# A change to a kernel

A Trainium2 kernel in Tile. Each change is traced through the code before it is run; then its result is given, and at the end why.

## The inputs

From the reference program:

~~~python
kernel_name = 'mk_conv_preact_d4_conv_nchw256_f1c7cb'
~~~

The reference program's inputs, by name, type and shape:

~~~text
x: float32 [4, 256, 56, 56]
L0_conv_reduce_w: float32 [64, 256]
L0_conv_reduce_b: float32 [64]
L0_conv_span_w: float32 [784, 64]
L0_conv_span_b: float32 [784]
L1_conv_w1: float32 [256, 256, 3, 3]
L1_conv_g1: float32 [256]
L1_conv_b1: float32 [256]
L1_conv_rm1: float32 [256]
L1_conv_rv1: float32 [256]
L1_conv_w2: float32 [256, 256, 3, 3]
L1_conv_g2: float32 [256]
L1_conv_b2: float32 [256]
L1_conv_rm2: float32 [256]
L1_conv_rv2: float32 [256]
L2_conv_w1: float32 [64, 256]
L2_conv_bn1_gamma: float32 [64]
L2_conv_bn1_beta: float32 [64]
L2_conv_bn1_mean: float32 [64]
L2_conv_bn1_var: float32 [64]
L2_conv_w2: float32 [784, 64]
L2_conv_b2: float32 [784]
L2_conv_bn2_gamma: float32 [256]
L2_conv_bn2_beta: float32 [256]
L2_conv_bn2_mean: float32 [256]
L2_conv_bn2_var: float32 [256]
L3_conv_W: float32 [256, 256]
L3_conv_b: float32 [256]
~~~

## The kernel

This version passes the check below. Parts that the changes do not touch are left out, as marked.

~~~python
from contextlib import ExitStack
import numpy as np
import concourse.bass as bass
import concourse.tile as tile
from concourse import mybir
from concourse._compat import with_exitstack
from concourse.masks import make_identity
F32 = mybir.dt.float32
AF = mybir.ActivationFunctionType
ALU = mybir.AluOpType
PSUM = bass.MemoryType.PSUM
DRAM = bass.MemoryType.DRAM
P = 128
B, C, H, W = 4, 256, 56, 56
NB = C // P
HW = H * W
PAD = 3
HP, WP = H + 2 * PAD, W + 2 * PAD
R = 64
G, GC = 16, 16
GB = P // GC
KK = 7
CR = 8
NCHUNK = H // CR
GN_EPS = 1e-5
BN_EPS = 1e-5
TY, TX = 3, 8
QY, QX = TY + KK - 1, TX + KK - 1
Q = QY * QX
NTY, NTX = -(-H // TY), W // TX
# ... lines 31 to 41 left out
WT, WPOS = W // 4, 6
CV_ROWS = 20
C1_ROWS = [(0, 20), (20, 38), (38, 56)]
C2_ROWS = [(0, 16), (16, 36), (36, 56)]
ST_ROWS = 4
(L1_G1, L1_B1, L1_M1, L1_V1, L1_G2, L1_B2, L1_M2, L1_V2, L2_G, L2_B, L2_M, L2_V, L3_B) = range(13)
(L0_RB, L2_G1, L2_B1, L2_M1, L2_V1) = range(5)
def run(g):
    for _ in g:
        pass
# ... lines 52 to 71 left out
):
    nc = tc.nc
    const = ctx.enter_context(tc.tile_pool(name="const", bufs=1))
    small = ctx.enter_context(tc.tile_pool(name="small", bufs=3))
# ... lines 76 to 113 left out
    bn = {}
    def batch_norms():
# ... lines 116 to 124 left out
        s1, t1 = bn_fold("bn1", by_channel, L1_G1, L1_B1, L1_M1, L1_V1, NB)
        s2, t2 = bn_fold("bn2", by_channel, L1_G2, L1_B2, L1_M2, L1_V2, NB)
# ... lines 127 to 133 left out
        bn.update(par=par_of, s1=s1, t1=t1, s2=s2, t2=t2, s3=s3, t3=t3, s4=s4_of, t4=t4)
    norm_sb = const.tile([P, 4, B, 2, NB], F32, name="norm_sb")
    norms = [[[norm_sb[:, i, b, k, :] for k in range(2)] for b in range(B)] for i in range(4)]
    def new_sums(n, pool, bufs=2):
        return pool.tile([P, n, 6], F32, name="st", bufs=bufs)
    def norm_steps(st, one_bank, layer, b, cb):
        rstd, shift = (t[:, cb : cb + 1] for t in norms[layer][b])
        mv = small.tile([P, 2], F32, name="mv")
        nc.vector.bn_aggr(mv, st)
        yield
        ps = one_bank()
        nc.tensor.matmul(ps[:, 0:1], gavg_sb, mv[:, 0:1], start=True, stop=True)
        yield
        gm = small.tile([P, 1], F32, name="gm")
        nc.vector.tensor_copy(gm, ps[:, 0:1])
        d = small.tile([P, 1], F32, name="d")
        nc.vector.tensor_sub(d, mv[:, 0:1], gm)
        nc.vector.tensor_mul(d, d, d)
        nc.vector.tensor_add(d, d, mv[:, 1:2])
        yield
        ps = one_bank()
        nc.tensor.matmul(ps[:, 0:1], gavg_sb, d, start=True, stop=True)
        yield
        rsqrt_eps(rstd, ps[:, 0:1], GN_EPS)
        yield
        nc.vector.scalar_tensor_tensor(shift, gm, -1.0, rstd, ALU.mult, ALU.mult)
        yield
    def mark():
        return len(nc.cur_bb.bb.instructions)
    def in_order(since):
        last = {}
        for i in nc.cur_bb.bb.instructions[since:]:
            if i.engine in last:
                tc.add_manual_dep(
                    i,
                    last[i.engine].name,
                    mybir.DependencyInfo(mybir.DependencyClass.NoSync, mybir.DependencyReason.DATA),
                    reason="program order",
                )
            last[i.engine] = i
    def field(t):
        return t[:, ZF : ZF + KK * QX].rearrange("p (y x) -> p y x", x=QX)[:, :, :KK]
    def involution_layer(layer, xin, xout, red, span, sb):
        with ExitStack() as es:
            wpool = es.enter_context(tc.tile_pool(name="iw", bufs=1))
            big = es.enter_context(tc.tile_pool(name="ibig", bufs=1))
            work = es.enter_context(tc.tile_pool(name="iwork", bufs=2))
            banks = es.enter_context(tc.tile_pool(name="banks", bufs=4, space=PSUM))
            def two_banks():
                return banks.tile([P, 2, 512], F32, name="ps")
            def one_bank():
                return two_banks()[:, 0, :]
            xs_of = {}
            def load(b, cb, parts=1):
                t = big.tile([P, HW], F32, name="xs", bufs=3)
                xs_of[b, cb] = t
                n = NCHUNK // parts
                for j in range(0, NCHUNK, n):
                    at = slice(j * CR * W, min(j + n, NCHUNK) * CR * W)
                    nc.sync.dma_start(t[:, at], xin[b][cb][:, at])
# ... lines 194 to 200 left out
            def make_tables(z_sb, zb_sb, span, sb, scratch, eng):
# ... lines 202 to 229 left out
                pair = two_banks()
# ... lines 231 to 246 left out
            def sums(b, cb):
# ... lines 248 to 252 left out
            sums_of = {}
            units = [(b, cb) for b in range(B) for cb in range(NB)]
            columns = [(b, cb, tx) for b, cb in units for tx in range(NTX)]
# ... lines 256 to 258 left out
            def next_strip():
# ... lines 260 to 262 left out
                rstd, shift = (t[:, cb : cb + 1] for t in norms[layer][b])
                st = strip_sb
                strips.append(st)
                lo, hi = max(0, tx * TX - PAD), min(W, tx * TX + TX + PAD)
                at = lo - (tx * TX - PAD)
# ... lines 268 to 280 left out
            def next_windows():
# ... lines 282 to 286 left out
                ps = two_banks().rearrange("p i n -> p (i n)")
# ... lines 288 to 291 left out
                for j in range(1, TY):
                    cut = TY * QX * j
                    at = window(j)
                    nc.sync.dma_start(xw[: Q - cut, at : at + n, :], xw[cut:Q, 0:n, :])
                    eng = nc.sync if layer == 2 or j == 1 else nc.gpsimd
                    eng.dma_start(xw[Q - cut : Q, at : at + n, :], xw[:cut, 1 : 1 + n, :])
            h_of = {}
            def bottleneck(b):
                rstd, shift = norms[layer][b]
# ... lines 301 to 307 left out
                ps = one_bank()
# ... lines 309 to 322 left out
                for j in range(NH):
                    rows = min(ROWS_H, H - j * ROWS_H)
                    ps = one_bank()
# ... lines 326 to 342 left out
            def tap_matrices(b, cb, hooks):
                hp = h_of[b]
                kt = big.tile([Q, GB, TP // PB, NT, PB], F32, name="kt")
                for n in range(GB // 2 * TP // PB):
                    gp, pb = divmod(n, TP // PB)
                    ps = two_banks()
# ... lines 349 to 360 left out
                    if n % 4 == 1:
                        for i in range(2):
                            for k in range(PB):
                                nc.scalar.activation(
# ... lines 365 to 367 left out
                                    bias=zb_sb[:, cb * GB + g0 + i, p0 + k : p0 + k + 1],
# ... lines 369 to 381 left out
            def apply(b, cb, kt, tx, xw):
                img = xs_of[b, cb].rearrange("p (h w) -> p h w", w=W)
                y0 = 0
                for ng, tys, nty, rows in O_PARTS:
                    pair = two_banks()
# ... lines 387 to 403 left out
                    part = un.rearrange("p (i n) -> p i n", i=nb)
# ... lines 405 to 433 left out
            def gx_tile():
                return work.tile([P, CR * W], F32, name="gx", bufs=3)
# ... lines 436 to 439 left out
                    xs_of[None] = big.tile([P, HW], F32, name="xs", bufs=3)
                return xs_of[None][:, at : at + n]
            def channel_mean(b, cb):
                xs = xs_of[b, cb]
                rstd, shift = norms[3][b]
                if cb == 0:
                    first_of[b] = small.tile([P, NB], F32, name="first")
# ... lines 447 to 460 left out
                ps = one_bank()
                pair = two_banks()
                for j in range(4):
                    at = slice(32 * j, 32 * j + 32)
                    nc.tensor.matmul(ps[at, 0:1], by[1], one, start=True, stop=True)
                for j in range(NCHUNK):
                    at = slice(32 * (j % 4), 32 * (j % 4) + 32)
                    nc.tensor.matmul(
                        pair[at, j // 4, : CR * W], by[0], xs[:, j * CR * W : (j + 1) * CR * W], start=True, stop=True
                    )
                add = small.tile([P, 1], F32, name="add")
                nc.vector.tensor_copy(add, ps[:, 0:1])
                for k in range(2):
                    n = min(4, NCHUNK - 4 * k)
                    ms = dead(b, cb, (2 * cb + k) * CR * W, CR * W)
                    nc.scalar.activation(
                        ms[: 32 * n], pair[: 32 * n, k, : CR * W], AF.Identity, bias=add[: 32 * n]
                    )
                    nc.sync.dma_start(m_dram[b][cb][4 * k : 4 * k + n], ms[0 : 32 * n : 32])
                nc.sync.dma_start(m2_of[cb], m_dram[b][cb].rearrange("j (r w) -> (j r) w", w=W))
                yield
            def gate_factors(b):
                w3_sb = [dead(b, 1, 4 * CR * W + ci * C, C) for ci in range(NB)]
                for ci in range(NB):
                    nc.sync.dma_start(w3_sb[ci], w3[ci * P : (ci + 1) * P])
                cf = small.tile([P, NB], F32, name="cf")
                cf_of[b] = cf
                yield
                for co in range(NB):
                    ps = one_bank()
                    for ci in range(NB):
                        nc.tensor.matmul(
                            ps[:, 0:1],
                            w3_sb[ci][:, co * P : (co + 1) * P],
                            first_of[b][:, ci : ci + 1],
                            start=(ci == 0),
                            stop=(ci == NB - 1),
                        )
                    nc.scalar.activation(
                        cf[:, co : co + 1], ps[:, 0:1], AF.Sigmoid, bias=cp[:, co, L3_B : L3_B + 1]
                    )
                yield
                ps = one_bank()
                for i in range(2):
                    at = slice(i * R, i * R + W)
                    for cb in range(NB):
                        nc.tensor.matmul(
                            ps[at, :H],
                            m2_of[cb],
                            cs_sb[:, i * H : (i + 1) * H],
# ... lines 511 to 513 left out
                yield
                for i in range(2):
                    at = slice(i * R, i * R + W)
                    nc.vector.tensor_copy(half[at], ps[at, :H])
                yield
                ps = one_bank()
                nc.tensor.matmul(ps[:H, :W], half, cs2_sb, start=True, stop=True)
                scale = small.tile([P, NB], F32, name="gscale")
                bias = small.tile([P, NB], F32, name="gbias")
                nc.vector.tensor_mul(scale, cf, norms[3][b][0])
                nc.vector.tensor_scalar_add(scale, scale, 1.0)
                nc.vector.tensor_mul(bias, cf, norms[3][b][1])
                gate_of[b] = scale, bias
                yield
                sf = small.tile([H, W], F32, name="sf", bufs=1)
                nc.vector.tensor_copy(sf, ps[:H, :W])
                nc.sync.dma_start(sf_dram[b].rearrange("j (r w) -> (j r) w", w=W), sf)
                yield
            sf_of, gate_of = {}, {}
            def gate_chunk(b, j, cb):
                rstd, shift = norms[3][b]
                at = slice(j * CR * W, (j + 1) * CR * W)
                if cb == 0:
                    sf_of[b] = work.tile([P, CR * W], F32, name="sfb", bufs=2)
                    nc.gpsimd.dma_start(sf_of[b], sf_dram[b][j : j + 1].to_broadcast([P, CR * W]))
                sf = sf_of[b]
                xs = gx_tile()
                nc.gpsimd.dma_start(xs, xout[b][cb][:, at])
                yield
                xn = work.tile([P, CR * W], F32, name="gn", bufs=1)
                nc.gpsimd.tensor_scalar(
                    xn, xs, rstd[:, cb : cb + 1], shift[:, cb : cb + 1], ALU.mult, ALU.add
                )
                scale, bias = (t[:, cb : cb + 1] for t in gate_of[b])
                nc.gpsimd.tensor_scalar(xs, xs, scale, bias, ALU.mult, ALU.add)
                nc.gpsimd.tensor_tensor(xn, xn, sf, ALU.mult)
                nc.gpsimd.tensor_tensor(xs, xs, xn, ALU.add)
                nc.gpsimd.dma_start(ov[b, cb][:, at], xs)
                yield
            def last_gates(b):
                rstd, shift = norms[3][b]
                for j in range(NCHUNK):
                    at = slice(j * CR * W, (j + 1) * CR * W)
                    sf = one_bank()[:, : CR * W]
# ... lines 558 to 566 left out
                    for cb in range(NB):
                        xs = xs_of[b, cb][:, at]
                        xn = gx_tile()
                        nc.scalar.activation(
                            xn, xs, AF.Identity, bias=shift[:, cb : cb + 1], scale=rstd[:, cb : cb + 1]
                        )
                        nc.vector.scalar_tensor_tensor(xn, sf, cf_of[b][:, cb : cb + 1], xn, ALU.add, ALU.mult)
                        eng = nc.vector if cb == 1 else nc.gpsimd
                        eng.tensor_tensor(xs, xs, xn, ALU.add)
                        (nc.sync if cb == 1 else nc.gpsimd).dma_start(ov[b, cb][:, at], xs)
            def step(g):
                return lambda: next(g, None)
            def place(hooks, g, at):
                for n in at:
                    hooks.setdefault(n, []).append(step(g))
            def norm_of(layer, b, cb, st):
                return norm_steps(st, one_bank, layer, b, cb)
            hooks0 = {}
            if layer == 0:
                for cb in range(NB):
                    run(sums(0, cb))
                    run(norm_of(0, 0, cb, sums_of[0, cb]))
                scratch = big.tile([P, HW], F32, name="xs", bufs=3)
                run(bottleneck(0))
                run(make_tables(z_sb, zb_sb, span, sb, scratch, nc.scalar))
                batch_norms()
                n0 = NB * KK * KK * GB + KK * KK + ZN
                z2 = scratch[:, n0 : n0 + G // 2 * ZN].rearrange("p (g z) -> p g z", g=G // 2)
                n0 += G // 2 * ZN
                zb2 = scratch[:Q, n0 : n0 + G * TP].rearrange("p (g t) -> p g t", g=G)
                tables2 = make_tables(z2, zb2, span2, sb2, scratch, nc.sync)
# ... lines 598 to 600 left out
                since = mark()
                place(hooks0, tables2, (3, 14, 21))
                hooks0.setdefault(22, []).append(save)
            else:
                since = mark()
                nc.scalar.dma_start(z_sb, z2_dram)
                nc.scalar.dma_start(zb_sb, zb2_dram)
                run(bottleneck(0))
            next_strip()
            for i in range(NXW):
                hooks0.setdefault(2 + 5 * i, []).extend((next_windows, next_strip))
            def last_column(sums):
                return lambda: sums(NTX - 1)
            def load_step(b, cb):
                return lambda: load(b, cb)
            chunks, begun = [], [0, 0]
            def advance(i):
                def go():
                    if begun[i] < len(chunks):
                        next(chunks[begun[i]], None)
# ... lines 621 to 624 left out
            for u, (b, cb) in enumerate(units):
                hooks = hooks0 if u == 0 else {}
                if prev is not None:
                    pb, pc, st, last_sums = prev
                    hooks.setdefault(1, []).append(last_column(last_sums))
                    place(hooks, norm_of(layer + 1, pb, pc, st), (2, 6, 7, 11, 12, 13))
                    if layer == 2:
                        place(hooks, channel_mean(pb, pc), (13, 17))
                        if pc == 1:
                            place(hooks, gate_factors(pb), (17, 24, 27, 28, 30, 31))
                    if layer == 2 and cb == 1 and b > 0:
                        for n in (16, 22, 28):
                            hooks.setdefault(n, []).extend((next_gate, next_load))
                if b + 1 < B:
                    n = (23 if u == 0 else 16) if layer == 0 else (26, 21)[cb]
                    hooks.setdefault(n, []).append(load_step(b + 1, cb))
                if layer == 0 and cb == 1 and b + 1 < B:
                    place(hooks, norm_of(0, b + 1, 0, sums_of[b + 1, 0]), (15, 19, 20, 24, 25, 26))
                kt = tap_matrices(b, cb, hooks)
                early = [[] for _ in range(NTX)]
                late = [[] for _ in range(NTX)]
                if b + 1 < B:
                    if layer == 0:
                        g = sums(b + 1, cb)
                        if cb == 0:
                            for tx in range(NTX):
                                late[tx].append(step(g))
                        else:
                            late[0] += [step(g)] * 4
                            late[1] += [step(g)] * 4
                            def norm_last():
                                yield from norm_of(0, b + 1, 1, sums_of[b + 1, 1])
                            g = norm_last()
                            late[1].append(step(g))
                            late[2] += [step(g)] * 2
                            late[3] += [step(g)] * 3
                            g = bottleneck(b + 1)
                            late[3].append(step(g))
                            late[4] += [step(g)] * 4
                            late[5] += [step(g)] * 3
                            early[6] += [step(g)] * 2
                    elif cb == 1:
                        g = bottleneck(b + 1)
                        late[0].append(step(g))
                        late[1] += [step(g)] * 2
                        for tx in range(2, 6):
                            late[tx].append(step(g))
                        early[6] += [step(g)] * 2
# ... lines 673 to 675 left out
                        late[1] += [next_load, next_load]
                    for tx in range(2, NTX) if cb == 0 else range(NTX - 1):
                        late[tx] += [next_gate, next_load]
                st = new_sums(NTX, work, 3)
                img = xs_of[b, cb].rearrange("p (h w) -> p h w", w=W)
                def column_sums(tx, st=st, img=img):
                    nc.vector.bn_stats(st[:, tx, :], img[:, :, tx * TX : (tx + 1) * TX])
                for tx in range(NTX):
                    for f in early[tx]:
                        f()
                    apply(b, cb, kt, tx, xws[u * NTX + tx])
                    next_windows()
                    next_strip()
                    if tx > 0:
                        column_sums(tx - 1)
                    for f in late[tx]:
                        f()
                if layer == 0 or b + 1 < B:
                    (nc.gpsimd if layer == 0 else nc.sync).dma_start(xout[b][cb], xs_of[b, cb])
                prev = b, cb, st, column_sums
            b, cb, st, last_sums = prev
            last_sums(NTX - 1)
            run(norm_of(layer + 1, b, cb, st))
            if layer == 2:
                factors = gate_factors(b)
                run(channel_mean(b, cb))
                for _ in range(4):
                    next(factors)
                last_gates(b)
            in_order(since)
    def conv_layer(xin, xout):
# ... lines 707 to 742 stand in the diff
            ph2 = wpool.tile([P, 4, NB, H + 2, WT + 1], F32, name="ph2")
            nc.gpsimd.memset(ph2[:, 0, :, :, 0:1], 0.0)
            nc.gpsimd.memset(ph2[:, 1, :, :, WT : WT + 1], 0.0)
# ... lines 746 to 902 stand in the diff
def _layout(inputs):
    f = {k: np.asarray(v) for k, v in inputs.items()}
    def span(w):
        w = w.reshape(NB, GB, KK * KK, R).transpose(0, 3, 2, 1)
        return w.reshape(NB * R, KK * KK, GB)
    def span_bias(b):
        return np.repeat(b.reshape(G, KK * KK), GC, axis=0)
    def conv(w):
        return w.transpose(1, 2, 3, 0).reshape(C, 9, C)
    cpar = [f[f"L1_conv_{n}"] for n in ("g1", "b1", "rm1", "rv1", "g2", "b2", "rm2", "rv2")]
    cpar += [f[f"L2_conv_bn2_{n}"] for n in ("gamma", "beta", "mean", "var")]
    cpar += [f["L3_conv_b"]]
    rpar = [f["L0_conv_reduce_b"]]
    rpar += [f[f"L2_conv_bn1_{n}"] for n in ("gamma", "beta", "mean", "var")]
    n = np.arange(H)
    angle = 2.0 * np.pi * ((n[:, None] * n[None, :]) % H) / H
    cos, sin = np.cos(angle), np.sin(angle)
    cs2 = np.zeros((P, W))
    cs2[:W] = cos
    cs2[R : R + W] = -sin
    arrays = {
        "x": f["x"],
        "red0": f["L0_conv_reduce_w"].T,
        "red2": f["L2_conv_w1"].T,
        "span0": span(f["L0_conv_span_w"]),
        "span2": span(f["L2_conv_w2"]),
        "sb0": span_bias(f["L0_conv_span_b"]),
        "sb2": span_bias(f["L2_conv_b2"]),
        "wc1": conv(f["L1_conv_w1"]),
        "wc2": conv(f["L1_conv_w2"]),
# ... lines 933 to 939 left out
    return {k: np.ascontiguousarray(v) for k, v in arrays.items()}
def kernel(**inputs):
    import concourse.bacc as _bacc
    from concourse.bass_utils import run_bass_kernel_spmd as _run
    nc = _bacc.Bacc("TRN2", target_bir_lowering=False, num_devices=1)
    arrays, args = {}, []
    for name, a in _layout(inputs).items():
        arrays[f"in_{name}_dram"] = a
        args.append(
            nc.dram_tensor(f"in_{name}_dram", a.shape, mybir.dt.from_np(a.dtype), kind="ExternalInput").ap()
        )
    args.append(nc.dram_tensor("out_0_dram", (B, C, H, W), F32, kind="ExternalOutput").ap())
# ... lines 952 to 955 left out
~~~

## The check

Each version is built for the chip and then run in the instruction-level simulator with its race detector on. The run must end, and the outputs must be finite and agree with the reference within bounds. A version can fail by a data race, a semaphore race, a deadlock, NaN or inf, wrong values, a read of memory that it has not written, or a refusal by the build. The simulator fills memory that was never written with NaN and refuses most reads of bytes that still belong to an earlier tile. Tile gives a tile its slot at its first write; tiles of one tag take their slots in the order in which the code first writes them, while other ready work may be reordered; a deadlock over slots is found when the kernel is built.

## Change 1, to the kernel above

~~~diff
--- before.py
+++ after.py
@@ -707,36 +707,44 @@
         with ExitStack() as es:
             wpool = es.enter_context(tc.tile_pool(name="cw", bufs=1))
             work = es.enter_context(tc.tile_pool(name="cwork", bufs=2))
-            mm_ps = es.enter_context(tc.tile_pool(name="cmm_ps", bufs=6, space=PSUM))
-            gn_ps = es.enter_context(tc.tile_pool(name="cgn_ps", bufs=2, space=PSUM))
+            mm_ps = es.enter_context(tc.tile_pool(name="cmm_ps", bufs=8, space=PSUM))
             def one_bank():
-                return gn_ps.tile([P, 512], F32, name="gn")
-            xb_of = {}
-            def load(b):
-                xb_of[b] = work.tile([P, NB, HW], F32, name="xb", bufs=1)
-                y0 = 0
-                for _, y1 in C1_ROWS:
-                    y1 = min(H, y1 + 1)
-                    for cb in range(NB):
-                        nc.sync.dma_start(xb_of[b][:, cb, y0 * W : y1 * W], xin[b][cb][:, y0 * W : y1 * W])
-                    y0 = y1
-            u_sb = [wpool.tile([P, NB, 3, WPOS, C], F32, name=f"u{i}_sb") for i in range(2)]
-            def weights(i):
-                u, wc = u_sb[i], (wc1, wc2)[i]
+                return mm_ps.tile([P, 512], F32, name="mm")
+            tt, stt = nc.vector.tensor_tensor, nc.vector.scalar_tensor_tensor
+            ptt = nc.gpsimd.tensor_tensor
+            u1_sb = wpool.tile([P, NB, 4, WPOS, C], F32, name="u1_sb")
+            u2_sb = wpool.tile([P, NB, 3, WPOS, C], F32, name="u2_sb")
+            def new_xr():
+                return work.tile([P, CV_ROWS * W], F32, name="xr")
+            def row_weights(u, wc):
+                ws = []
                 for ci in range(NB):
                     w = wc[ci * P : (ci + 1) * P].rearrange("c (y x) n -> c y x n", y=3)
-                    w1 = work.tile([P, 3, C], F32, name="w1")
-                    nc.scalar.dma_start(u[:, ci, :, 0, :], w[:, :, 0, :])
-                    nc.scalar.dma_start(u[:, ci, :, 5, :], w[:, :, 2, :])
+                    w1 = new_xr()[:, : 3 * C].rearrange("p (y n) -> p y n", y=3)
+                    nc.scalar.dma_start(u[:, ci, :3, 0, :], w[:, :, 0, :])
+                    nc.scalar.dma_start(u[:, ci, :3, 5, :], w[:, :, 2, :])
                     nc.scalar.dma_start(w1, w[:, :, 1, :])
-                    w0, w2 = u[:, ci, :, 0, :], u[:, ci, :, 5, :]
-                    u1, u2, u3, u4 = (u[:, ci, :, k, :] for k in range(1, 5))
-                    nc.vector.tensor_tensor(u2, w0, w2, ALU.add)
-                    nc.vector.tensor_tensor(u1, u2, w1, ALU.add)
-                    nc.vector.tensor_tensor(u2, u2, w1, ALU.subtract)
-                    nc.vector.scalar_tensor_tensor(u4, w2, 4.0, w0, ALU.mult, ALU.add)
-                    nc.vector.scalar_tensor_tensor(u3, w1, 2.0, u4, ALU.mult, ALU.add)
-                    nc.vector.scalar_tensor_tensor(u4, w1, -2.0, u4, ALU.mult, ALU.add)
+                    ws.append((w1, *(u[:, ci, :3, k, :] for k in range(WPOS))))
+                yield
+                for w1, w0, u1, u2, u3, u4, w2 in ws:
+                    tt(u2, w0, w2, ALU.add)
+                    tt(u1, u2, w1, ALU.add)
+                    tt(u2, u2, w1, ALU.subtract)
+                    yield
+                for w1, w0, u1, u2, u3, u4, w2 in ws:
+                    stt(u4, w2, 4.0, w0, ALU.mult, ALU.add)
+                    stt(u3, w1, 2.0, u4, ALU.mult, ALU.add)
+                    stt(u4, w1, -2.0, u4, ALU.mult, ALU.add)
+                    yield
+            def y_tile(k):
+                return work.tile([P, NB * CV_ROWS * WT], F32, name=f"y{k}", bufs=1)
+            def column_weights(ci, ks, eng, scratch):
+                at = slice(ks[0], ks[1] + 1, ks[1] - ks[0])
+                w0, w1, w2, w3_ = (u1_sb[:, ci, y, at, :] for y in range(4))
+                s = y_tile(scratch)[:, : 2 * C].rearrange("p (k n) -> p k n", k=2)
+                eng.tensor_tensor(s, w0, w2, ALU.add)
+                eng.tensor_tensor(w3_, s, w1, ALU.subtract)
+                eng.tensor_tensor(w1, s, w1, ALU.add)
             ph1 = wpool.tile([P, 4, CV_ROWS + 2, WT + 1], F32, name="ph1")
             nc.gpsimd.memset(ph1[:, 0, :, 0:1], 0.0)
             nc.gpsimd.memset(ph1[:, 1, :, WT : WT + 1], 0.0)
@@ -746,157 +754,362 @@
             for j in range(4):
                 for y in (0, H + 1):
                     nc.gpsimd.memset(ph2[:, j, :, y, :], 0.0)
-            norm_of = {}
-            def norm(b):
+            scale_of = {}
+            def scales(b):
                 rstd, shift = norms[1][b]
-                shift2 = small.tile([P, NB], F32, name="shift2")
-                nc.vector.tensor_add(shift2, shift, bn["t2"])
-                norm_of[b] = rstd, shift, shift2
+                t = small.tile([P, 3, NB], F32, name="cscale")
+                nc.vector.tensor_add(t[:, 0, :], shift, bn["t2"])
+                nc.vector.reciprocal(t[:, 1, :], rstd)
+                nc.vector.tensor_mul(t[:, 1, :], t[:, 1, :], bn["s2"])
+                nc.vector.tensor_scalar_mul(t[:, 2, :], t[:, 1, :], 1.0 / 6)
+                scale_of[b] = t
+            s1_6 = wpool.tile([P, NB], F32, name="s1_6")
+            nc.vector.tensor_scalar_mul(s1_6, bn["s1"], 1.0 / 6)
+            n_chunks = 3 * B
+            xb_of, v_of, v2_of, xr_of = {}, {}, {}, {}
+            def rows1(i):
+                y0, y1 = C1_ROWS[i % 3]
+                return y0, y1, max(0, y0 - 1), min(H, y1 + 1)
+            def load(i, ci):
+                _, _, lo, hi = rows1(i)
+                xb = work.tile([P, (CV_ROWS + 2) * W], F32, name="xb", bufs=1)
+                xb_of[i, ci] = xb
+                nc.sync.dma_start(xb[:, : (hi - lo) * W], xin[i // 3][ci][:, lo * W : hi * W])
+            def load_residual(i, co):
+                y0, y1 = C2_ROWS[i % 3]
+                xr = new_xr()
+                xr_of[i, co] = xr
+                nc.sync.dma_start(xr[:, : (y1 - y0) * W], xin[i // 3][co][:, y0 * W : y1 * W])
+            def phases(i, ci):
+                y0, y1, lo, hi = rows1(i)
+                n, r0 = y1 - y0 + 2, lo - (y0 - 1)
+                rstd, shift = norms[1][i // 3]
+                if y0 == 0:
+                    nc.vector.memset(ph1[:, :, 0, :], 0.0)
+                if y1 == H:
+                    nc.vector.memset(ph1[:, :, n - 1, :], 0.0)
+                xr = xb_of[i, ci][:, : (hi - lo) * W].rearrange("p (r t j) -> p j r t", t=WT, j=4)
+                for j in range(4):
+                    q, t0 = (j + 1) % 4, (j + 1) // 4
+                    nc.scalar.activation(
+                        ph1[:, q, r0 : r0 + hi - lo, t0 : t0 + WT],
+                        xr[:, j],
+                        AF.Identity,
+                        bias=shift[:, ci : ci + 1],
+                        scale=rstd[:, ci : ci + 1],
+                    )
+                    yield
             def transform(v, ci, ph, n):
                 d = [ph[:, j, :, :WT] for j in range(4)] + [ph[:, j, :, 1:] for j in range(2)]
                 vs = [v[:, k, ci, : n * WT].rearrange("p (r t) -> p r t", t=WT) for k in range(WPOS)]
+                ptt(vs[0], d[0], d[2], ALU.subtract)
+                ptt(vs[5], d[5], d[3], ALU.subtract)
+                yield
                 tmp = [work.tile([P, CV_ROWS + 2, WT], F32, name=f"d{k}", bufs=1) for k in range(3)]
                 a, c, e = (t[:, :n] for t in tmp)
-                tt, stt = nc.vector.tensor_tensor, nc.vector.scalar_tensor_tensor
                 stt(a, d[2], -4.0, d[4], ALU.mult, ALU.add)
+                yield
                 stt(c, d[1], -4.0, d[3], ALU.mult, ALU.add)
+                yield
                 tt(vs[1], a, c, ALU.add)
+                yield
                 tt(vs[2], a, c, ALU.subtract)
+                yield
                 tt(c, d[4], d[2], ALU.subtract)
+                yield
                 tt(e, d[3], d[1], ALU.subtract)
+                yield
                 stt(vs[3], e, 2.0, c, ALU.mult, ALU.add)
+                yield
                 stt(vs[4], e, -2.0, c, ALU.mult, ALU.add)
-                tt(a, d[0], d[2], ALU.subtract)
-                stt(vs[0], c, 0.25, a, ALU.mult, ALU.add)
-                tt(a, d[5], d[3], ALU.subtract)
-                stt(vs[5], e, -4.0, a, ALU.mult, ALU.add)
-            def new_v():
-                return work.tile([P, WPOS, NB, (CV_ROWS + 2) * WT], F32, name="v")
-            def input1(b, i):
-                y0, y1 = C1_ROWS[i]
+                yield
+                stt(vs[0], c, 0.25, vs[0], ALU.mult, ALU.add)
+                yield
+                stt(vs[5], e, -4.0, vs[5], ALU.mult, ALU.add)
+                yield
+            def new_v(key):
+                v_of[key] = work.tile([P, WPOS, NB, (CV_ROWS + 2) * WT], F32, name="v")
+                return v_of[key]
+            def input1(i, ci):
+                y0, y1, _, _ = rows1(i)
                 n = y1 - y0 + 2
-                lo, hi = max(0, y0 - 1), min(H, y1 + 1)
-                rstd, shift, _ = norm_of[b]
-                v = new_v()
+                v = new_v((1, i)) if ci == 0 else v_of[1, i]
+                yield from transform(v, ci, ph1[:, :, :n, :], n)
+            def input2(i, ci):
+                y0, y1 = C2_ROWS[i % 3]
+                v = new_v((2, i)) if ci == 0 else v_of[2, i]
+                yield from transform(v, ci, ph2[:, :, ci, y0 : y1 + 2, :], y1 - y0 + 2)
+            def columns(i, k):
+                y0, y1, _, _ = rows1(i)
+                m = (y1 - y0) // 2
+                v = v_of[1, i][:, k]
+                top, bottom = (
+                    v[:, :, r * WT : (r + 2 * m) * WT].rearrange("p c (r e t) -> p c e r t", e=2, t=WT) for r in (0, 2)
+                )
+                d = [top[:, :, 0], top[:, :, 1], bottom[:, :, 0], bottom[:, :, 1]]
+                for pair in (((1, 2, ALU.add), (2, 1, ALU.subtract)), ((0, 2, ALU.subtract), (1, 3, ALU.subtract))):
+                    t = work.tile([P, 2 * NB, CV_ROWS // 2 * WT], F32, name="v2", bufs=5)
+                    v2_of.setdefault((i, k), []).append(t)
+                    for e, (p, q, op) in enumerate(pair):
+                        o = t[:, e * NB : (e + 1) * NB, : m * WT].rearrange("p c (r t) -> p c r t", t=WT)
+                        ptt(o, d[p], d[q], op)
+            KS = (1, 2, 3, 4, 0, 5)
+            def run_all(items, n):
+                for _ in range(min(n, len(items))):
+                    items.pop(0)()
+            def conv1(i, after, tail):
+                y0, y1, _, _ = rows1(i)
+                n = y1 - y0
+                m = n // 2 * WT
+                mi = {k: y_tile(t) for k, t in ((1, 0), (2, 1), (3, 2), (4, 3), (0, 4), (5, 5))}
+                mi = {k: t[:, : NB * n * WT] for k, t in mi.items()}
+                a, b = (y_tile(t)[:, : NB * n * WT] for t in (6, 7))
+                for s, k in enumerate(KS):
+                    (va, vb) = v2_of[i, k]
+                    banks = []
+                    for v2, e, y in ((va, 0, 1), (va, 1, 3), (vb, 0, 0), (vb, 1, 2)):
+                        ps = one_bank()
+                        banks.append(ps[:, : NB * m])
+                        for co in range(NB):
+                            for ci in range(NB):
+                                nc.tensor.matmul(
+                                    ps[:, co * m : (co + 1) * m],
+                                    u1_sb[:, ci, y, k, co * P : (co + 1) * P],
+                                    v2[:, e * NB + ci, :m],
+                                    start=(ci == 0),
+                                    stop=(ci == NB - 1),
+                                )
+                    m1, m2, m0, m3 = banks
+                    h = work.tile([P, NB * CV_ROWS // 2 * WT], F32, name="h")[:, : NB * m]
+                    nc.scalar.copy(h, m1)
+                    o = mi[k].rearrange("p (r e t) -> p e r t", e=2, t=WT)
+                    by_row_ = lambda t: t.rearrange("p (r t) -> p r t", t=WT)
+                    tt(o[:, 0], by_row_(h), by_row_(m2), ALU.add)
+                    tt(h, h, m2, ALU.subtract)
+                    run_all(after[2 * s], 99)
+                    stt(o[:, 0], o[:, 0], 0.5, by_row_(m0), ALU.mult, ALU.add)
+                    stt(o[:, 1], by_row_(h), 0.5, by_row_(m3), ALU.mult, ALU.subtract)
+                    if s + 2 < WPOS:
+                        columns(i, KS[s + 2])
+                    if s == 1:
+                        ptt(a, mi[1], mi[2], ALU.add)
+                    if s == 2:
+                        tt(mi[1], mi[2], mi[1], ALU.subtract)
+                    if s == 3:
+                        ptt(b, mi[3], mi[4], ALU.add)
+                    if s == 4:
+                        tt(mi[3], mi[3], mi[4], ALU.subtract)
+                        stt(mi[0], a, -1.0 / 6, mi[0], ALU.mult, ALU.add)
+                        stt(mi[0], b, 1.0 / 24, mi[0], ALU.mult, ALU.add)
+                        ptt(b, b, a, ALU.subtract)
+                    run_all(after[2 * s + 1], 99)
+                def outputs(*js):
+                    for j in js:
+                        y = (mi[0], mi[3], b, mi[5])[j].rearrange("p (c r t) -> p c r t", c=NB, t=WT)
+                        s1 = s1_6 if j in (1, 2) else bn["s1"]
+                        q, t0 = (j + 1) % 4, (j + 1) // 4
+                        for co in range(NB):
+                            nc.scalar.activation(
+                                ph2[:, q, co, y0 + 1 : y1 + 1, t0 : t0 + WT],
+                                y[:, co],
+                                AF.Relu,
+                                bias=bn["t1"][:, co : co + 1],
+                                scale=s1[:, co : co + 1],
+                            )
+                def first():
+                    stt(mi[5], mi[1], 1.0 / 6, mi[5], ALU.mult, ALU.add)
+                    outputs(0)
+                def second():
+                    stt(mi[5], mi[3], 1.0 / 3, mi[5], ALU.mult, ALU.add)
+                    stt(mi[3], mi[3], 0.5, mi[1], ALU.mult, ALU.add)
+                    outputs(2, 3)
+                tail += [first, second, lambda: outputs(1)]
+            def conv2(i, after, sums, tail):
+                y0, y1 = C2_ROWS[i % 3]
+                n = y1 - y0
+                m = n * WT
+                bb = i // 3
+                rstd, sc = norms[1][bb][0], scale_of[bb]
+                v = v_of[2, i]
+                tiles = {}
+                def part(k, co):
+                    if k not in tiles:
+                        tiles[k] = y_tile({"q": 1, "p": 0, "t": 3, "r": 2, "ya": 4, "yd": 5}[k])
+                    return tiles[k][:, co * m : (co + 1) * m]
+                for co in range(NB):
+                    x = xr_of[i, co][:, : n * W]
+                    xj = x.rearrange("p (r t j) -> p j r t", t=WT, j=4)
+                    def residual(y, j, x=xj, co=co):
+                        s = sc[:, 2 if j in (1, 2) else 1, co : co + 1]
+                        y = y.rearrange("p (r t) -> p r t", t=WT)
+                        stt(y, y, s, x[:, j], ALU.mult, ALU.add)
+                    def rectified(y, j, co=co):
+                        nc.scalar.activation(
+                            rj[:, j],
+                            y.rearrange("p (r t) -> p r t", t=WT),
+                            AF.Relu,
+                            bias=sc[:, 0, co : co + 1],
+                            scale=rstd[:, co : co + 1],
+                        )
+                    for s, k in enumerate(KS):
+                        ps = one_bank()[:, :m]
+                        j = 0
+                        for ci in range(NB):
+                            for dy in range(3):
+                                nc.tensor.matmul(
+                                    ps,
+                                    u2_sb[:, ci, dy, k, co * P : (co + 1) * P],
+                                    v[:, k, ci, dy * WT : dy * WT + m],
+                                    start=(j == 0),
+                                    stop=(j == NB * 3 - 1),
+                                )
+                                j += 1
+                        if s == 0:
+                            q = part("q", co)
+                            nc.scalar.copy(q, ps)
+                        elif s == 1:
+                            p = part("p", co)
+                            tt(p, q, ps, ALU.add)
+                            tt(q, ps, q, ALU.subtract)
+                        elif s == 2:
+                            t = part("t", co)
+                            nc.scalar.copy(t, ps)
+                        elif s == 3:
+                            r = part("r", co)
+                            tt(r, t, ps, ALU.add)
+                            tt(t, t, ps, ALU.subtract)
+                        elif s == 4:
+                            res = work.tile([P, CV_ROWS * W], F32, name="res", bufs=1)[:, : n * W]
+                            rj = res.rearrange("p (r t j) -> p j r t", t=WT, j=4)
+                            ya = part("ya", co)
+                            stt(ya, p, -1.0 / 6, ps, ALU.mult, ALU.add)
+                            stt(ya, r, 1.0 / 24, ya, ALU.mult, ALU.add)
+                            residual(ya, 0)
+                            rectified(ya, 0)
+                            tt(r, r, p, ALU.subtract)
+                            residual(r, 2)
+                            rectified(r, 2)
+                        else:
+                            yd = part("yd", co)
+                            stt(yd, q, 1.0 / 6, ps, ALU.mult, ALU.add)
+                            stt(yd, t, 1.0 / 3, yd, ALU.mult, ALU.add)
+                            residual(yd, 3)
+                            rectified(yd, 3)
+                            stt(t, t, 0.5, q, ALU.mult, ALU.add)
+                            residual(t, 1)
+                            rectified(t, 1)
+                        run_all(after[WPOS * co + s], 99)
+                    def finish(x=x, res=res, co=co):
+                        ptt(x, x, res, ALU.add)
+                        nc.gpsimd.dma_start(xout[bb][co][:, y0 * W : y1 * W], x)
+                    def stats(ks, x=x, co=co):
+                        for k in ks:
+                            at = (k * ST_ROWS - y0) * W
+                            nc.vector.bn_stats(sums[co][:, k, :], x[:, at : at + ST_ROWS * W])
+                    ks = list(range(y0 // ST_ROWS, y1 // ST_ROWS))
+                    rest = [finish, lambda f=stats, ks=ks: f(ks[:2]), lambda f=stats, ks=ks: f(ks[2:])]
+                    if co == 0:
+                        for at, f in zip((6, 9, 10), rest):
+                            after[at].append(f)
+                    else:
+                        tail += rest
+            def step(g):
+                return lambda: next(g, None)
+            def place(after, g, at):
+                for k in at:
+                    after[k].append(step(g))
+            order = [(1, 0)]
+            for i in range(1, n_chunks):
+                order += [(1, i), (2, i - 1)]
+            order.append((2, n_chunks - 1))
+            sums_of = {}
+            load(0, 0)
+            weights1, weights2 = row_weights(u1_sb, wc1), row_weights(u2_sb, wc2)
+            next(weights1)
+            run(phases(0, 0))
+            load(0, 1)
+            run(input1(0, 0))
+            next(weights1)
+            column_weights(0, (1, 2), nc.gpsimd, 0)
+            run(phases(0, 1))
+            load(1, 0)
+            run(input1(0, 1))
+            next(weights1)
+            column_weights(1, (1, 2), nc.gpsimd, 1)
+            scales(0)
+            for k in KS[:2]:
+                columns(0, k)
+            run(weights1)
+            for k, (ks, eng) in enumerate((((3, 4), nc.vector), ((0, 5), nc.gpsimd))):
                 for ci in range(NB):
-                    if y0 == 0:
-                        nc.gpsimd.memset(ph1[:, :, 0, :], 0.0)
-                    if y1 == H:
-                        nc.gpsimd.memset(ph1[:, :, n - 1, :], 0.0)
-                    xr = xb_of[b][:, ci, lo * W : hi * W].rearrange("p (r t j) -> p j r t", t=WT, j=4)
-                    r0 = lo - (y0 - 1)
-                    for j in range(4):
-                        q, t0 = (j + 1) % 4, (j + 1) // 4
-                        nc.scalar.activation(
-                            ph1[:, q, r0 : r0 + hi - lo, t0 : t0 + WT],
-                            xr[:, j],
-                            AF.Identity,
-                            bias=shift[:, ci : ci + 1],
-                            scale=rstd[:, ci : ci + 1],
-                        )
-                    transform(v, ci, ph1[:, :, :n, :], n)
-                return v
-            def input2(i):
-                y0, y1 = C2_ROWS[i]
-                v = new_v()
-                for ci in range(NB):
-                    transform(v, ci, ph2[:, :, ci, y0 : y1 + 2, :], y1 - y0 + 2)
-                return v
-            def products(v, u, co, n):
-                ms = {}
-                for k in (1, 2, 3, 4, 0, 5):
-                    ps = mm_ps.tile([P, 512], F32, name="mm")
-                    i = 0
-                    for ci in range(NB):
-                        for dy in range(3):
-                            nc.tensor.matmul(
-                                ps[:, : n * WT],
-                                u[:, ci, dy, k, co * P : (co + 1) * P],
-                                v[:, k, ci, dy * WT : (dy + n) * WT],
-                                start=(i == 0),
-                                stop=(i == NB * 3 - 1),
-                            )
-                            i += 1
-                    ms[k] = ps[:, : n * WT]
-                tmp = [work.tile([P, CV_ROWS * WT], F32, name=f"y{k}") for k in range(6)]
-                p, q, r, t, y0, y3 = (x[:, : n * WT] for x in tmp)
-                tt, stt = nc.vector.tensor_tensor, nc.vector.scalar_tensor_tensor
-                nc.scalar.mul(q, ms[1], -1.0 / 6)
-                stt(p, ms[2], -1.0 / 6, q, ALU.mult, ALU.add)
-                stt(q, ms[2], 1.0 / 6, q, ALU.mult, ALU.add)
-                nc.scalar.mul(t, ms[3], 1.0 / 24)
-                stt(r, ms[4], 1.0 / 24, t, ALU.mult, ALU.add)
-                stt(t, ms[4], -1.0 / 24, t, ALU.mult, ALU.add)
-                tt(y0, ms[0], p, ALU.add)
-                tt(y0, y0, r, ALU.add)
-                stt(y3, t, 8.0, q, ALU.mult, ALU.add)
-                tt(y3, y3, ms[5], ALU.add)
-                stt(q, t, 2.0, q, ALU.mult, ALU.add)
-                stt(p, r, 4.0, p, ALU.mult, ALU.add)
-                return [y.rearrange("p (r t) -> p r t", t=WT) for y in (y0, q, p, y3)]
-            def conv1(v, i):
-                y0, y1 = C1_ROWS[i]
-                for co in range(NB):
-                    ys = products(v, u_sb[0], co, y1 - y0)
-                    for j in range(4):
-                        q, t0 = (j + 1) % 4, (j + 1) // 4
-                        nc.scalar.activation(
-                            ph2[:, q, co, y0 + 1 : y1 + 1, t0 : t0 + WT],
-                            ys[j],
-                            AF.Relu,
-                            bias=bn["t1"][:, co : co + 1],
-                            scale=bn["s1"][:, co : co + 1],
-                        )
-            def conv2(b, v, i, sums):
-                y0, y1 = C2_ROWS[i]
-                n = (y1 - y0) * W
-                rstd, _, shift2 = norm_of[b]
-                for co in range(NB):
-                    xr = work.tile([P, CV_ROWS * W], F32, name="xr", bufs=3)
-                    xs = xr[:, :n]
-                    nc.sync.dma_start(xs, xin[b][co][:, y0 * W : y1 * W])
-                    res = work.tile([P, CV_ROWS * W], F32, name="res", bufs=1)
-                    nc.scalar.activation(
-                        res[:, :n], xs, AF.Identity, bias=shift2[:, co : co + 1], scale=rstd[:, co : co + 1]
-                    )
-                    ys = products(v, u_sb[1], co, y1 - y0)
-                    rj = res[:, :n].rearrange("p (r t j) -> p j r t", t=WT, j=4)
-                    for j in range(4):
-                        nc.vector.scalar_tensor_tensor(
-                            rj[:, j], ys[j], bn["s2"][:, co : co + 1], rj[:, j], ALU.mult, ALU.add
-                        )
-                    nc.vector.scalar_tensor_tensor(xs, res[:, :n], 0.0, xs, ALU.max, ALU.add)
-                    for k in range(y0 // ST_ROWS, y1 // ST_ROWS):
-                        at = (k * ST_ROWS - y0) * W
-                        nc.vector.bn_stats(sums[co][:, k, :], xs[:, at : at + ST_ROWS * W])
-                    nc.gpsimd.dma_start(xout[b][co][:, y0 * W : y1 * W], xs)
-            load(0)
-            norm(0)
-            v = input1(0, 0)
-            weights(0)
-            for b in range(B):
-                for i in range(3):
-                    nv = input1(b, i + 1) if i < 2 else None
-                    if i == 2:
-                        nv = input2(0)
-                    if i == 2 and b + 1 < B:
-                        load(b + 1)
-                    conv1(v, i)
-                    v = nv
-                    if b == 0 and i == 0:
-                        weights(1)
-                sums = [new_sums(H // ST_ROWS, work) for _ in range(NB)]
-                for i in range(3):
-                    if i < 2:
-                        nv = input2(i + 1)
-                        if i == 1 and b + 1 < B:
-                            norm(b + 1)
-                    elif b + 1 < B:
-                        nv = input1(b + 1, 0)
-                    conv2(b, v, i, sums)
-                    v = nv
-                for co in range(NB):
-                    run(norm_steps(sums[co], one_bank, 2, b, co))
+                    column_weights(ci, ks, eng, 2 + 2 * k + ci)
+            run(phases(1, 0))
+            load(1, 1)
+            next(weights2)
+            since = mark()
+            tail1, tail2 = [], []
+            for s, (conv, i) in enumerate(order):
+                after = [[] for _ in range(12)]
+                nxt = order[s + 1] if s + 1 < len(order) else None
+                if conv == 1:
+                    if tail2:
+                        after[0].append(tail2.pop(0))
+                    if nxt is not None and nxt[0] == 2:
+                        j = nxt[1]
+                        place(after, input2(j, 0), (0, 0, 0, 1, 1, 2, 2, 3, 3, 4, 4))
+                        place(after, input2(j, 1), (4, 5, 5, 5, 6, 6, 7, 7, 8, 8, 9))
+                        if j == 0:
+                            place(after, weights2, (5, 7, 9, 11, 11))
+                        if i + 1 < n_chunks:
+                            g = phases(i + 1, 0)
+                            place(after, g, (6, 7, 8, 9, 9))
+                            after[9].append(lambda i=i: load(i + 1, 1))
+                    else:
+                        j = nxt[1]
+                        place(after, input1(j, 0), (0, 0, 0, 1, 1, 2, 2, 3, 3, 4, 4))
+                        g = phases(j, 1)
+                        place(after, g, (5, 5, 5, 5, 5))
+                        after[5].append(lambda j=j: load(j + 1, 0))
+                        place(after, input1(j, 1), (6, 6, 7, 7, 8, 8, 8, 9, 9, 9, 9))
+                        for k in range(2):
+                            after[10].append(lambda j=j, k=k: columns(j, KS[k]))
+                    conv1(i, after, tail1)
+                else:
+                    if i % 3 == 0:
+                        sums_of[i // 3] = [new_sums(H // ST_ROWS, work, 4) for _ in range(NB)]
+                    for k, f in zip((0, 0, 1), tail1):
+                        after[k].append(f)
+                    tail1 = []
+                    for f in tail2:
+                        after[1].append(f)
+                    tail2 = []
+                    load_residual(i, 0)
+                    if nxt is not None and nxt[0] == 1:
+                        j = nxt[1]
+                        place(after, input1(j, 0), (1, 2, 2, 2, 3, 3, 3, 3, 3, 4, 4))
+                        place(after, phases(j, 1), (4, 4, 5, 5, 5))
+                        if j + 1 < n_chunks:
+                            after[5].append(lambda j=j: load(j + 1, 0))
+                        place(after, input1(j, 1), (6, 6, 6, 7, 7, 7, 8, 8, 8, 9, 9))
+                        for k in range(2):
+                            after[9 + k].append(lambda j=j, k=k: columns(j, KS[k]))
+                    elif nxt is not None:
+                        j = nxt[1]
+                        place(after, input2(j, 0), (3, 4, 4, 4, 5, 5, 5, 5, 5, 6, 6))
+                        place(after, input2(j, 1), (6, 7, 7, 7, 8, 8, 8, 9, 9, 10, 10))
+                    after[2].append(lambda i=i: load_residual(i, 1))
+                    if i % 3 == 2 and i + 1 < n_chunks:
+                        after[8].append(lambda i=i: scales(i // 3 + 1))
+                    if i % 3 == 0 and i > 0:
+                        for co in range(NB):
+                            g = norm_steps(sums_of[i // 3 - 1][co], one_bank, 2, i // 3 - 1, co)
+                            place(after, g, [4 + co, 5 + co, 6 + co, 7 + co, 8 + co, 9 + co])
+                    conv2(i, after, sums_of[i // 3], tail2)
+            for f in tail2:
+                f()
+            for co in range(NB):
+                run(norm_steps(sums_of[B - 1][co], one_bank, 2, B - 1, co))
+            in_order(since)
     involution_layer(0, src[0], src[1], red0, span0, sb0)
     conv_layer(src[1], src[2])
     involution_layer(2, src[2], src[3], red2, span2, sb2)
~~~

### Trace

1. The diff, hunk by hunk.
- Hunk 1: `cgn_ps` goes and `cmm_ps` gets 8 banks, tag `mm`. It adds `u1_sb` [P,2,4,6,256], `u2_sb`, staged `row_weights` (tag `xr`, 2 slots), `y_tile` (tags `y0`..`y7`, `bufs=1`, 560 floats) and `column_weights`.
- Hunk 2a: `scales`, `s1_6`, per-chunk `load` (tag `xb`, 1 slot), `load_residual`, and generators `phases`, `transform`, `input1`, `input2`.
- Hunk 2b: `columns` (tag `v2`, 5 slots); `conv1` with tag `h` and a deferred tail; `conv2` with `res` and a deferred tail.
- Hunk 2c: a new prologue, the `order` loop with `tail1`/`tail2`, and `in_order(since)`.

2. SBUF, bytes per partition.
- New: u1 49152, u2 36864, ph1 5280, ph2 27840, xr 8960, y 17920, xb 4928, d 3696, v 29568, v2 11200, h 2240, res 4480, st 1344, s1_6 about 32. Total 203504.
- Old: xb 25088, u 73728, w1 6144, ph 33120, d 3696, v 29568, y 13440, xr 13440, res 4480, st 672. Total 203376.
- Growth is about 128 bytes, and about 9 KiB remain below 208 KiB. The contents of `const` and `small` are left out, so a refusal for space is not shown.

3. PSUM and operands. `conv1` uses `NB * m` = 2·10·14 = 280 columns and `conv2` uses 20·14 = 280, both within 512. The two `co` groups in one bank run one after the other. The Trainium skill, page "PSUM — Partial Sum Buffer", states that a first matmul clears bits and leaves data, so the finished `co = 0` sum survives. Each vector instruction has one PSUM input, because `h`, `q` and `t` are copied out first. The `ptt` operands are all SBUF tiles.

4. Weights. `column_weights` slices are `slice(1,3,1)`, `slice(3,5,1)` and `slice(0,6,5)`, and the scratch is 512 of 560 floats. k = 0 and 5 are altered only after `run(weights1)` has read them. `weights2` needs 4 steps after its DMAs and gets 5, in `conv1(1)`, ahead of `conv2(0)`. Both weight sets are complete before their first matmul.

5. Arithmetic.
- Columns: row 0 = m0 + ½(m1+m2) and row 1 = ½(m1−m2) − m3, with v2 = d1+d2, d2−d1, d0−d2, d1−d3. This is F(2,3).
- Rows: y0 = M0 − a/6 + b/24; y2 = (b−a)/6 through `s1_6`; y3 = M5 + (M2−M1)/6 + (M3−M4)/3; y1 = (½(M3−M4) + M2−M1)/6. Each equals the old `products`.
- `conv2`: relu(rstd·(y·s2/rstd + x) + shift + t2), then `x += res`, matches the old form.
- `transform` has 11 yields and is placed 11 times.

6. Slots of `xb`, `v`, `v2`, `xr`, `res`.
- `load(1,0)` follows `phases(0,1)`, `load(1,1)` follows `phases(1,0)`, and `load(2,0)` follows `phases(1,1)` in `after[5]`.
- `v(2,0)` is first written in `conv1(1)`, after all `columns(0, ·)` have read `v(1,0)`.
- `columns(i, KS[s+2])` is traced after the matmuls that free two `v2` slots.
- `finish` for `co = 0` sits at `after[6]`, before the second `res` is written at index 10.
- `load_residual(i,1)` at `after[2]` follows the old stats at `after[1]`.
None of these tags waits on a later instruction.

7. The order list is (1,0), (1,1), (2,0), (1,2), (2,1), …, (1,11), (2,10), (2,11). Is `tail1` always run before the next `conv1`?
- s = 0: `conv1(0)` ends with `tail += [first, second, lambda: outputs(1)]`, so `tail1` has 3 items.
- s = 1: the branch `if conv == 1` touches only `tail2.pop(0)`. `tail1` is left alone, and `conv1(1)` raises it to 6 items.
- s = 2: `for k, f in zip((0, 0, 1), tail1)` places the first three items, those of chunk 0. Then `tail1 = []` drops the three of chunk 1.
- s = 3, 4 and later: one `conv1` precedes each `conv2`, so its three items are all placed.
The answer is no for the first two trips.

8. The `y` slots across s = 0 to 2. In `conv1(0)`, `mi[1]` is the tile of tag `y0`, with one slot.
- Its last readers are `stt(mi[5], mi[1], 1.0 / 6, ...)` in `first` and `stt(mi[3], mi[3], 0.5, mi[1], ...)` in `second`. Both are vector instructions, traced in `after[0]` of `conv2(0)`.
- `conv1(1)` makes a new `y0` tile and first writes it at its s = 0 with `tt(o[:, 0], by_row_(h), by_row_(m2), ALU.add)`, also on the vector engine and traced earlier.
- That write needs the slot, and the slot is released only after `first` and `second` of chunk 0.
- All these instructions lie after `since = mark()`, and `in_order(since)` chains the instructions of each engine in traced order.
- `first` therefore comes after the write of `conv1(1)`, which waits for `first`.
The cycle does not depend on timing. Tags `y2` and `y5` close the same kind of cycle, since `second` reads `mi[3]` and `mi[5]`.

9. Who writes `ph2` before its first read? `input2(0, 0)` is placed in `after[0]` of `conv1(1)` and reads `ph2[:, :, 0, 0:18, :]`. The only writers of rows 1 to 20 are the `outputs` of chunk 0, traced later in `conv2(0)`. At that point only the memset border is written, so `ptt(vs[0], d[0], d[2], ...)` would read unwritten bytes in a simulated run. Rows 21 to 38 of image 0 are never written, their tail having been dropped, and `input2(1, ·)` reads rows 16 to 37. Both faults can show only once the kernel has been built.

10. Remaining places. `norm_steps` has 6 yields and gets 6 places, and the last stats of an image (`after[1]`) precede it (`after[4]` onward). Tag `st` has 4 slots for two images of two tiles each. `scales(b+1)` runs in `conv2` with i % 3 = 2, before `conv2(3)` reads `scale_of[1]`. The last trip (2,11) gets `input2(11)` in `conv2(10)` from index 3, after the tail of `conv1(11)` at indices 0 and 1.

11. Ranking. The slot cycle of step 8 is certain on every schedule and is found when the kernel is built. The unwritten `ph2` reads of step 9 are also certain, but they need the simulator and so come second. A refusal for space is possible only through pools that are left out, with about 128 bytes of growth. The forecast is a deadlock at build, on tag `y0` between the first write of `conv1(1)` and the deferred `first` of `conv1(0)`.

Verdict before the run: it deadlocks (chance of passing: 2 in 100).

### Result

The version deadlocked.

~~~text
DeadlockException: Deadlock detected!
Tile xb_8535 (needed by I-8536, InstDMACopy from kernel.py::777) is waiting for a slot of tag 'xb' (without tag= or offset=, a tile's tag is its name) of pool 'cwork' (bufs=1); all of that tag's slots are held by xb_8203.
Tile y0_8321 (needed by I-8351, InstTensorTensor from kernel.py::887) is waiting for a slot of tag 'y0' (without tag= or offset=, a tile's tag is its name) of pool 'cwork' (bufs=1); all of that tag's slots are held by y0_8077.
Tile h_8428 (needed by I-8429, InstTensorCopy from kernel.py::884) is waiting for a slot of tag 'h' (without tag= or offset=, a tile's tag is its name) of pool 'cwork' (bufs=2); all of that tag's slots are held by h_8349, h_8391.
Tile mm_8418 (needed by I-8419, InstMatmult from kernel.py::875) is waiting for a slot of tag 'mm' (without tag= or offset=, a tile's tag is its name) of pool 'cmm_ps' (bufs=8); all of that tag's slots are held by mm_8334, mm_8339, mm_8344, mm_8376, mm_8381, mm_8386, mm_8408, mm_8413.
If the tiles on a line above must be live at the same time, raise bufs= for their tag or give some of them another tag.
  line 1165, in kernel: with tile.TileContext(nc) as tc:
~~~

## Trying a fix

Steps 7 to 9 found this. y0_8321 is the `y0` tile of `conv1(1)`; y0_8077 is `mi[1]` of `conv1(0)`, whose deferred readers come later. The waits on `xb`, `h` and `mm` follow. Chunk 0's tail must run before `conv1(1)` begins, since `after[0]` follows its `y0` write.

~~~diff
--- before.py
+++ after.py
@@ -1053,4 +1053,6 @@
                 nxt = order[s + 1] if s + 1 < len(order) else None
                 if conv == 1:
+                    while tail1:
+                        tail1.pop(0)()
                     if tail2:
                         after[0].append(tail2.pop(0))
~~~

All three deferred items of chunk 0 are now traced before `conv1(1)` and `input2(0, 0)`, so the `y` slots are released, `ph2` rows 1 to 20 are written, and `conv2(0)` receives only chunk 1's three items. Later `conv1` calls find `tail1` empty. No tile or byte is added. The remaining risk is a fault hidden behind the build failure; the recounted slots and hook orders show none, so a pass is likely. Chance of passing: 89 in 100.

The patched version passed the check.

The run bears out step 8, with the list that step 7 walks: once chunk 0's tail is traced before `conv1(1)`, the kernel builds and passes in the simulator; it was not run on a chip. The loop cures the fault, dropped chunk 1 tail included. It gives up only the deferral of chunk 0's tail; the tails of all later chunks are still deferred. The same call could stand right after `conv1(i, after, tail1)` when the next entry is again a `conv1`.

## Why change 1 failed

A slot is freed only after the last access of its tile, and `in_order(since)` fixes each engine's instructions in traced order, so a reader of a `bufs=1` tile that these chains hold behind the first write of its tag's next tile can never run, since that write waits for the reader. Tracing such a reader before that write avoids the cycle. Before the change `conv1` read the results of `products` within the same call, and no reader was carried past the next write.

A second rule covers `ph2` and the dropped tail: every deferred write must be traced before its first reader.

On a chip. The build stops while the instructions are being ordered, so no program exists and nothing reaches a chip.

The trace in hindsight. Steps 7, 8 and 9 decide the case, and they hold for the first trips. One clause of step 7 is false without effect: "one `conv1` precedes each `conv2`" fails for the last trip (2,11), which follows `conv2(10)` and finds `tail1` already empty. Step 6's "None of these tags waits on a later instruction" holds although the message lists `xb`, since that holder's readers are traced before the waiting load. Step 2 left space open because of the pools it could not see; the patched version has the same tiles and builds, which settles it. The unwritten `ph2` reads of step 9 never ran, and the patched version does not have them.

To carry over. When a change defers a stage's last reads into a list that a later stage runs, walk the first trips of the schedule and check that the list is emptied before the write that needs the slot of a tile it reads, above all where instructions are chained in traced order per engine, and before the first reader of what it writes.
